# A change to a kernel

A Trainium2 kernel in raw Bass. Each change is traced through the code before it is run; then its result is given, and at the end why.

## The inputs

The reference program's inputs, by name, type and shape:

~~~text
x: float32 [8, 512, 256]
condB_tauraws: float32 [8]
cond_256: float32 [8, 64]
condB_bn2: float32 [8]
cond_1024: float32 [8, 256]
itok_B_0_2: int32 [8]
L0_cond_tau_ctx: float32 []
L0_cond_Wg: float32 [256, 512]
L0_cond_bg: float32 [256]
L0_cond_Wn1: float32 [64, 256]
L0_cond_bn1: float32 [64]
L0_cond_Wsoma: float32 [256, 256]
L0_cond_bsoma: float32 [256]
L0_cond_Wtemp: float32 [256, 256]
L0_cond_btemp: float32 [256]
L0_cond_Wout: float32 [256, 256]
L0_cond_gamma: float32 [256]
L0_cond_beta: float32 [256]
L1_cond_expert_wi: float32 [4, 256, 1024]
L1_cond_expert_wo: float32 [4, 1024, 256]
L1_cond_share_wi: float32 [3, 256, 1024]
L1_cond_share_wo: float32 [3, 1024, 256]
L1_cond_gate_vecs: float32 [3, 4]
L1_cond_gate_w1: float32 [1024, 256]
L1_cond_gate_w2: float32 [256, 4]
~~~

## The kernel

This version passes the check below. Parts that the changes do not touch are left out, as marked.

~~~python
from contextlib import ExitStack
import numpy as np
import concourse.bass as bass
from concourse import mybir
ALU = mybir.AluOpType
ACT = mybir.ActivationFunctionType
F32 = mybir.dt.float32
F32R = mybir.dt.float32r
I32 = mybir.dt.int32
AX_X = mybir.AxisListType.X
P = 128
B, T, E = 8, 512, 256
CT = E // P
D = 8
# ... lines 15 to 22 left out
UF = F // 2
UT = UF // P
UNITS = FFNS * F // UF
TPF = F // P
SLOTS = FFNS * TPF
LAG = 2
NU = 4
TT = T // P
# ... lines 31 to 37 stand in the diff
    0.5: ["mod_hidden"], 1.5: ["soma"], 2.5: ["mod", "gate_hidden"], 4.5: ["wgate"],
    25.5: ["tgate"], 28.5: ["out"], 32: ["turn"],
}
PLAN_SCALAR = {
    1: ["mod_hidden"], 2: ["soma"], 3: ["mod"], 4: ["gate_exp"], 5.5: ["wgate"],
    24.5: ["temp_hi"], 26: ["tgate"], 27: ["sg_hi"], 29.5: ["ln_sqrt"], 33: ["turn"], 34.5: ["x2_hi"],
# ... lines 44 to 60 left out
FIRST_PLANS = {
# ... lines 62 to 74 left out
LAST_PLANS = {
    "sync": {47: ["store0"], 55.5: ["store1"]}, "tensor": {41.5: ["gate_hidden"]}, "scalar": {43: ["gate_exp"]},
    "vector": {40: ["gate_part"], 42: ["gate_logits"], 43.5: ["gate_soft", "final_scale"],
               44.5: ["final_early0"], 45: ["final_early1"], 45.5: ["final_early2"], 46: ["final_early3"],
# ... lines 79 to 88 stand in the diff
HALF = T // 2
LAST_PASSES = ((0, slice(0, T)), (1, slice(0, T)), (2, slice(0, T)), (3, slice(0, HALF)), (4, slice(0, HALF)),
               (4, slice(HALF, T)), (3, slice(HALF, T)))
LAST_SLOTS = len(LAST_PASSES) * TPF
AGAIN = LAST_SLOTS - TPF
EDGE = 16
# ... lines 95 to 105 left out
        orders = ([], [])
# ... lines 107 to 118 left out
def build(nc, x, w_ctx, params, types_row, types_all, shared_wi, shared_wo, expert_wi, expert_wo,
# ... lines 120 to 123 left out
    with ExitStack() as ctx:
        def sb(name, shape, dt=F32):
            return ctx.enter_context(nc.sbuf_tensor(name, shape, dt))
        def sem(name):
            return ctx.enter_context(nc.semaphore(name))
# ... lines 129 to 134 left out
        ex = sb("ex", [P, 2, 2, CT * UF])
        hid_hi = sb("hid_hi", [P, NU, T], F32R)
        hid_lo = sb("hid_lo", [P, NU, T], F32R)
        wc_hi = sb("wc_hi", [P, W_ALL], F32R)
        wc_lo = sb("wc_lo", [P, W_ALL], F32R)
        gw1 = sb("gw1", [P, 8, E])
        y = sb("y", [P, 5, CT, T])
        x2 = sb("x2", [P, 2, CT, T])
        ct_hi = sb("ct_hi", [P, CT, T], F32R)
        ct_lo = sb("ct_lo", [P, CT, T], F32R)
        x2_hi_all = sb("x2_hi_all", [P, 2 * CT * T + CT * EDGE], F32R)
        par = sb("par", [P, C_ALL])
# ... lines 147 to 149 left out
        alpha = sb("alpha", [P, D + 1])
        x2_lo_all = sb("x2_lo_all", [P, 2 * CT * T + CT * EDGE], F32R)
        xt = [sb(f"xt{i}", [P, CT, T]) for i in range(2)]
        xg_hi_all = sb("xg_hi_all", [P, CT, EDGE + T], F32R)
        xg_lo_all = sb("xg_lo_all", [P, CT, EDGE + T], F32R)
        temporal = sb("temporal", [P, CT, T])
        soma = sb("soma", [P, CT, T])
        gates = sb("gates", [P, CT, T])
        trace = sb("trace", [P, CT, T])
        modh = sb("modh", [P, T])
        modh_hi = sb("modh_hi", [P, T], F32R)
        modh_lo = sb("modh_lo", [P, T], F32R)
        mod = sb("mod", [D, T])
        modb = sb("modb", [P, 2, 2, T])
        normed = sb("normed", [P, TT, E])
        ident = sb("ident", [P, P])
        ones = sb("ones", [P, P])
        blend_w = sb("blend_w", [P, CT, D])
# ... lines 168 to 183 left out
        stats = sb("stats", [P, TT, 6])
        meanvar = sb("meanvar", [P, TT, 2])
        std = sb("std", [P, TT])
        rstd = sb("rstd", [P, TT])
        eps = sb("eps", [P, 1])
        warmth = sb("warmth", [P, 1])
        ps_up = [ctx.enter_context(nc.psum_tensor(f"ps_up{i}", [P, T], F32)) for i in range(NU)]
        ps_down = [ctx.enter_context(nc.psum_tensor(f"ps_down{i}", [P, T], F32)) for i in range(CT)]
        ps_aux = [ctx.enter_context(nc.psum_tensor(f"ps_aux{i}", [P, T], F32)) for i in range(2)]
        par_loaded = sem("par_loaded")
        types_loaded = sem("types_loaded")
        wc_loaded = sems("wc_loaded", len(W_PARTS))
        ident_loaded = sem("ident_loaded")
        consts_ready = sem("consts_ready")
        consts_chain = sem("consts_chain")
# ... lines 199 to 205 stand in the diff
        wi_landed = sems("wi_landed", 2)
# ... lines 207 to 225 left out
        x_loaded = sems("x_loaded", 2)
# ... lines 227 to 231 left out
        modh_split = sem("modh_split")
        mod_ready = sem("mod_ready")
# ... lines 234 to 252 left out
        x2_ready = sem("x2_ready")
# ... lines 254 to 269 left out
        warm = sem("warm")
        open_hidden = sem("open_hidden")
        open_modh = sem("open_modh")
        open_mod = sem("open_mod")
        open_wgate = sem("open_wgate")
        open_wsig = sem("open_wsig")
        open_soma = sem("open_soma")
        open_select = sem("open_select")
        open_spread = sem("open_spread")
        open_modb = sems("open_modb", D // 2)
        open_diag = sem("open_diag")
# ... lines 281 to 294 stand in the diff
        open_soma1 = sem("open_soma1")
        open_x1_split = sem("open_x1_split")
        open_x1_done = sem("open_x1_done")
        open_out = sem("open_out")
        open_stats = sem("open_stats")
        open_meanvar = sem("open_meanvar")
        open_std = sem("open_std")
        open_rstd = sem("open_rstd")
# ... lines 303 to 308 stand in the diff
            return ap.bitcast(F32)
        def y_at(i, parity):
            return 4 if i == 1 and parity else i
        wi_hi, wi_lo = wi[:, :, 0, :], wi[:, :, 1, :]
# ... lines 313 to 318 stand in the diff
                       y[:, 1, :, :]]
        xg_hi, xg_lo = xg_hi_all[:, :, EDGE:EDGE + T], xg_lo_all[:, :, EDGE:EDGE + T]
# ... lines 321 to 328 stand in the diff
            return par[:, c + i:c + i + 1]
# ... lines 330 to 364 left out
        def _(sp):
# ... lines 366 to 428 left out
            def load_x(m):
                if m > 1:
                    sp.wait_ge(x2_ready, (m - 1) * 2)
                sp.dma_start(x_of(m).rearrange("p c t -> p (c t)"), x[m]).then_inc(x_loaded[m % 2], 16)
# ... lines 433 to 456 left out
            def beside(step, k, p):
# ... lines 458 to 463 left out
                elif step.startswith("modb"):
# ... lines 465 to 467 left out
                    if q >= 2:
                        sp.wait_ge(ema_in, (n - 1) * (2 * D) + 4 * (q - 1))
                    sp.dma_start(modb[:, q % 2, :, :], mod_scratch[2 * q:2 * q + 2, :].partition_broadcast(P))\
                        .then_inc(modb_loaded[q % 2], 16)
                elif step in ("store0", "store1"):
                    h = int(step[-1])
                    sp.wait_ge(final_mixed[h], (NS + 1 + h) * CT)
                    sp.dma_start(out[f].rearrange("p (c t) -> p c t", c=CT)[:, :, half(h)], x2[:, p.f_parity, :, half(h)])\
                        .then_inc(last_stored[h], 16)
                elif step == "store":
                    sp.wait_ge(mixed, f * 8 + 8)
# ... lines 479 to 486 stand in the diff
            load_raw_wi(0)
            load_raw_wo(0)
            load_raw_wi(1)
# ... lines 490 to 502 stand in the diff
            sp.wait_ge(types_loaded, 32)
# ... lines 504 to 510 left out
        def _(pe):
# ... lines 512 to 515 left out
            def up(b, at, parity, tokens=None, done=True, last=False):
                k, part = slot_of(at, last)
# ... lines 518 to 526 stand in the diff
                if j == 0 and b > 0 and at < SLOTS:
                    pe.wait_ge(wi_landed[u % 2], 16 * ((b - 1) * (UNITS // 2) + u // 2 + 1))
                if j == 0 and at >= AGAIN:
                    pe.wait_ge(again_loaded[u % 2], 64)
                ps = ps_up[at % NU][:, tokens]
                def weights(c):
                    if at >= AGAIN:
                        return [w[:, c, j * P:(j + 1) * P] for w in again_wi[u % 2]]
                    cols = slice(c * UF + j * P, c * UF + (j + 1) * P)
# ... lines 536 to 541 stand in the diff
                    pe.wait_ge(open_x2_split, 1)
                elif k == 0 and tokens.stop == T:
                    pe.wait_ge(x2_split, b + 1)
                for c in range(CT):
                    mm = pe.matmul(ps, weights(c)[0], x2_lo[:, parity, c, tokens], start=False, stop=c == CT - 1)
                if done:
                    mm.then_inc(up_done, 1)
            def down(b, at, last=False):
                k, tokens = slot_of(at, last)
# ... lines 551 to 587 left out
            def modulation(ps):
                at = slice(W_N2, W_N2 + P)
                pe.matmul(ps, wc_hi[:, at], modh_hi[:, :], start=True, stop=False)
                return pe.matmul(ps, wc_hi[:, at], modh_lo[:, :], start=False, stop=True)
# ... lines 592 to 599 left out
            def gate_product(ps, m, xh, xl):
                for i, (w, c, back) in enumerate(((W_SUM, 0, 0), (W_GATE, 0, 1), (W_GATE, 1, 1), (W_SUM, 1, 0))):
                    at = slice(w + c * E + m * P, w + c * E + (m + 1) * P)
                    tokens = slice(EDGE - back, EDGE - back + T)
                    mm = product(ps[:, :], wc_hi[:, at], wc_lo[:, at], xh[:, c, tokens], xl[:, c, tokens], i == 0, i == 3)
                return mm
            def beside(step, k, p):
# ... lines 607 to 620 left out
                elif step == "mod":
                    if n == 1:
                        pe.wait_ge(open_soma1, CT)
                    pe.wait_ge(modh_split, n + 1)
                    if later(p.aux[1]["mod"]):
                        pe.wait_ge(aux_free[1], p.aux[1]["mod"])
                    modulation(ps_aux[1][:, :]).then_inc(aux_ready[1], 1)
                elif step == "wgate":
                    xh, xl = (xg_hi_all, xg_lo_all) if n > 1 else (x1_hi_all, x1_lo_all)
                    for m in range(CT):
                        if later(p.aux[m]["wgate"]):
# ... lines 632 to 637 stand in the diff
                        if later(p.aux[m]["tgate"]):
                            pe.wait_ge(aux_free[m], p.aux[m]["tgate"])
                        for c in range(CT):
                            pe.matmul(ps_aux[m][:, :], wc_hi[:, at[m][c]], ct_hi[:, c, :], start=c == 0, stop=False)
                            pe.matmul(ps_aux[m][:, :], wc_lo[:, at[m][c]], ct_hi[:, c, :], start=False, stop=False)
                    pe.wait_ge(temp_split, n)
                    for m in range(CT):
                        for c in range(CT):
                            mm = pe.matmul(ps_aux[m][:, :], wc_hi[:, at[m][c]], ct_lo[:, c, :], start=False, stop=c == CT - 1)
                        mm.then_inc(aux_ready[m], 1)
# ... lines 648 to 671 left out
                elif step == "gate_hidden":
# ... lines 673 to 675 left out
                    pe.matmul(ps_aux[0][:, 0:E], ones[:, :], gpart[:, :], start=True, stop=True).then_inc(aux_ready[0], 1)
            def context(ps, w, xh, xl, start, stop, m=0):
                at = slice(w + m * P, w + (m + 1) * P)
                return product(ps, wc_hi[:, at], wc_lo[:, at], xh, xl, start, stop)
            def fill(place, bank=ps_down[0]):
                for _ in range(FILLERS[place]):
# ... lines 682 to 706 stand in the diff
                    pe.matmul(ps_up[d][:, :], select[:, d, :], mod[:, :], start=True, stop=True).then_inc(open_spread, 1)
                pe.wait_ge(wc_ready[2], 1)
                for m in range(CT):
                    for c in range(CT):
                        mm = context(ps_up[2 + m][:, :], W_SOMA + c * E, xg_hi[:, c, :], xg_lo[:, c, :], c == 0,
# ... lines 712 to 767 stand in the diff
            def hi(out_ap, in_ap):
                return act.activation(out_ap, in_ap, ACT.Copy)
            def both(t):
                return t[:, :, :]
            def wi_round(u):
                act.wait_ge(wi_loaded[u % 2], 16 * (u // 2 + 1))
                if u > 1:
                    act.wait_ge(up_done, (u - 1) * UT)
                if u > 1:
                    act.wait_ge(wi_kept[u % 2], 16 * (u // 2))
                hi(wi_hi[:, u % 2, :], raw_wi[:, u % 2, :]).then_inc(wi_hi_ready, 1)
            def wo_round(u):
                act.wait_ge(wo_loaded[u % 2], 16 * (u // 2 + 1))
                if u > 1:
                    act.wait_ge(down_done, (u - 1) * UT)
# ... lines 783 to 790 stand in the diff
                act.wait_ge(up_done, b * SLOTS + (k + 1))
                if later(b * SLOTS + (k + 1 - NU)):
                    act.wait_ge(down_done, b * SLOTS + (k + 1 - NU))
                act.activation(hid_hi[:, k % NU, tokens], ps_up[k % NU][:, tokens], ACT.Relu).then_inc(hid_hi_ready, 1)
# ... lines 795 to 805 left out
            def mixture(b, k, parity, last):
                if k % TPF == 0 and 0 < k < SLOTS:
                    read_out(b, k // TPF - 1, parity)
                if k + LAG < (LAST_SLOTS if last else SLOTS):
                    relu(b, k + LAG, last)
                elif not last:
                    relu(b + 1, k + LAG - SLOTS)
                m = k // 4
                if b == 0 and k % 4 == 0 and m + 1 < UNITS:
# ... lines 815 to 820 stand in the diff
                n, f = p.n, p.f
                if step == "next_x_hi":
                    act.wait_ge(x_loaded[(n + 1) % 2], ((n + 1) // 2 + 1) * 16)
                    hi(both(xg_hi), both(x_of(n + 1))).then_inc(x_hi_ready, 1)
                elif step == "soma":
                    for c in range(CT):
                        act.wait_ge(aux_ready[c], p.aux[c]["soma"] + 1)
# ... lines 828 to 871 left out
            def fetch_table(function):
                act.activation(warmth[:, :], eps[:, :], function).then_inc(warm, 1)
            def opening():
# ... lines 875 to 877 left out
                for c in range(CT):
                    act.activation(blend_w[:, c, :], par[:, C_BLEND + c * D:C_BLEND + (c + 1) * D], ACT.Exp,
                                   bias=soft[:, c:c + 1], accum_out=soft[:, 2 + c:3 + c]).then_inc(alpha_exp, 1)
                for t in range(TYPES):
                    act.activation(pairs[:, t, :], par[:, C_GV + t * NE:C_GV + (t + 1) * NE], ACT.Exp,
                                   bias=soft[:, 4 + t:5 + t], scale=10.0, accum_out=soft[:, 7 + t:8 + t])\
                        .then_inc(alpha_exp, 1)
                act.wait_ge(x_loaded[0], 16)
                hi(both(xg_hi), both(x_of(0))).then_inc(x_hi_ready, 1)
# ... lines 887 to 958 stand in the diff
            relu(0, 1)
            drive("scalar", mixture, beside)
        @block.vector
        def _(dve):
            def lo(out_ap, in_ap, hi_ap):
                return dve.tensor_tensor(out_ap, in_ap, f32(hi_ap), ALU.subtract)
            def both(t):
                return t[:, :, :]
# ... lines 967 to 971 left out
            def wi_rest(u):
                dve.wait_ge(wi_hi_ready, u + 1)
                lo(wi_lo[:, u % 2, :], raw_wi[:, u % 2, :], wi_hi[:, u % 2, :]).then_inc(wi_ready, 1)
# ... lines 975 to 990 left out
            def shared_gate_part(b, parity):
                dve.wait_ge(y_ready, b * 8 + 6)
                for i, q in enumerate((2, 3, 4, 5, 6, 7)):
# ... lines 994 to 996 left out
                    else:
                        dve.wait_ge(gate_part, b * 8 + i)
                        last = dve.scalar_tensor_tensor(gpart[:, :], gw1[:, q, :], first, gpart[:, :], ALU.mult, ALU.add)
                    last.then_inc(gate_part, 1)
            def mixture(b, k, parity, last):
                if k == 0 and b > 0:
                    add_expert_b(b - 1, slice(0, T), experts_ready)
                if k + LAG < (LAST_SLOTS if last else SLOTS):
                    relu_lo(b, k + LAG, last)
                elif not last:
                    relu_lo(b + 1, k + LAG - SLOTS)
                if b == 0 and k % 4 == 1 and (k + 3) // 4 < UNITS:
# ... lines 1009 to 1014 stand in the diff
                    expert_weights()
# ... lines 1016 to 1197 left out
            def blend_weights():
                dve.wait_ge(alpha_exp, 1 + CT)
                step(dve.reciprocal(soft[:, 13:15], soft[:, 2:4]))
                sync()
                for c in range(CT):
                    dve.tensor_scalar(blend_w[:, c, :], blend_w[:, c, :], soft[:, 13 + c:14 + c], None, ALU.mult)\
                        .then_inc(blend_ready, 1)
# ... lines 1205 to 1224 left out
            def open_gated(c):
                dve.wait_ge(open_wsig, c + 1)
                dve.tensor_tensor(gates[:, c, :], gates[:, c, :], x_of(0)[:, c, :], ALU.mult).then_inc(gated_ready, 1)
            def open_input(d, c):
                if d >= len(open_traces):
                    dve.wait_ge(open_sum, (d - len(open_traces) + 1) * CT)
                if d < OPEN_SPREAD:
                    dve.wait_ge(open_spread, d + 1)
                    modulation = ps_up[d][:, :]
                else:
                    dve.wait_ge(open_modb[d // 2], 16)
                    modulation = open_modulation[:, d // 2, d % 2, :]
# ... lines 1237 to 1251 stand in the diff
                last.then_inc(open_meanvar, 1)
            def open_norm_out(h):
                dve.wait_ge(open_std, h + 1)
                dve.reciprocal(rstd[:, 2 * h:2 * h + 2], std[:, 2 * h:2 * h + 2]).then_inc(open_rstd, 1)
                dve.wait_ge(open_meanvar, h + 1)
# ... lines 1257 to 1274 stand in the diff
                dve.wait_ge(x_hi_ready, 1)
                lo(both(xg_lo), both(x_of(0)), both(xg_hi)).then_inc(x_ready, 1)
                dve.wait_ge(wc_loaded[1], 16)
                to_x, to_ctx = slice(W_GATE, W_SUM), slice(W_SUM, W_SOMA)
                dve.tensor_tensor(raw_wc[:, to_ctx], raw_wc[:, to_x], raw_wc[:, to_ctx], ALU.add).then_inc(open_weights, 1)
                dve.tensor_scalar(raw_wc[:, to_x], raw_wc[:, to_x], alpha[:, D:D + 1], -1.0, ALU.mult, ALU.mult)\
                    .then_inc(open_weights, 1)
                dve.wait_ge(wc_hi_ready, 1)
                lo(wc_lo[:, 0:W_N2], raw_wc[:, 0:W_N2], wc_hi[:, 0:W_N2])
                at = slice(W_N2, W_N2 + P)
                lo(wc_hi[H1:P, at], raw_wc[H1:P, at], wc_hi[H1:P, at]).then_inc(wc_ready[0], 1)
                for i, at in enumerate((to_ctx, to_x)):
# ... lines 1287 to 1308 stand in the diff
                open_input(0, 1)
                for c in range(CT):
                    open_input(1, c)
                open_scan(0, 1)
                for d in range(1, D):
# ... lines 1314 to 1342 stand in the diff
                open_residual(0)
# ... lines 1344 to 1399 left out
    w_ctx = np.concatenate([
        rows(np.tile(a["L0_cond_Wn1"].T, (1, 2))), padded(np.tile(a["cond_256"].T, (2, 1)), P, P), rows(a["L0_cond_Wg"].T),
        rows(a["L0_cond_Wsoma"].T), rows(a["L0_cond_Wtemp"].T), rows(a["L0_cond_Wout"].T)], axis=1)
# ... lines 1403 to 1436 left out
~~~

## The check

Each version is built for the chip and then run in the instruction-level simulator with its race detector on. The run must end, and the outputs must be finite and agree with the reference within bounds. A version can fail by a data race, a semaphore race, a deadlock, NaN or inf, wrong values, a read of memory that it has not written, or a refusal by the build. The simulator fills memory that was never written with NaN and refuses most reads of bytes that still belong to an earlier tile.

## Change 1, to the kernel above

~~~diff
--- before.py
+++ after.py
@@ -31,7 +31,7 @@
 LN_EPS = 1e-5
 W_N1, W_N2, W_GATE, W_SUM, W_SOMA, W_TEMP, W_OUT, W_ALL = np.cumsum(
     [0, CT * P, P, CT * E, CT * E, CT * E, CT * E, CT * E]).tolist()
-W_PARTS = (slice(0, W_GATE), slice(W_GATE, W_SOMA), slice(W_SOMA, W_ALL))
+W_PARTS = (slice(0, W_GATE), slice(W_GATE, W_SOMA), slice(W_SOMA, W_TEMP), slice(W_TEMP, W_ALL))
 (C_BG, C_BSOMA, C_BTEMP, C_GAMMA, C_BETA, C_BN1, C_BN2, C_BLEND, C_TAU, C_GV, C_ALL) = np.cumsum(
     [0, CT, CT, CT, CT, CT, 1, 1, CT * D, D + 1, TYPES * NE]).tolist()
 PLAN_TENSOR = {
@@ -79,10 +79,11 @@
                47.5: ["final_late0"], 48.5: ["final_late1"], 49.5: ["final_late2"], 50.5: ["final_expert_b"],
                55.5: ["final_expert_a"]}, "gpsimd": {},
 }
-FILLERS = {"x": 20, "temp": 11, "out": 2, "normed1": 4}
+FILLERS = {"x": 7, "out": 6, "normed0": 6}
 OPEN_SPREAD = 2
-TILE_ROUNDS = {20: 2, 21: 3, 31: 4, 32: 5, 42: 6, 43: 7}
-TILE_RESTS = {2: 0, 3: 1, 26: 2, 27: 3, 33: 4, 34: 5, 44: 6, 45: 7}
+TILE_ROUNDS = {2: 0, 3: 1, 20: 2, 21: 3, 32: 4, 33: 5, 42: 6, 43: 7}
+TILE_RESTS = {3: 0, 4: 1, 26: 2, 27: 3, 33: 4, 34: 5, 44: 6, 45: 7}
+LATE_WEIGHTS_ROUND, LATE_WEIGHTS_REST = 1, 2
 GATE_PART_SLOT = 31
 FIRST_GATE_PART_SLOT = 38
 MIX_ORDER = (1, 2, 3, 0)
@@ -199,7 +200,6 @@
         alpha_exp = sem("alpha_exp")
         blend_ready = sem("blend_ready")
         wc_hi_ready = sem("wc_hi_ready")
-        wc_hi_last = sem("wc_hi_last")
         wc_ready = sems("wc_ready", len(W_PARTS))
         wi_loaded = sems("wi_loaded", 2)
         wo_loaded = sems("wo_loaded", 2)
@@ -281,14 +281,10 @@
         open_in_dve = sem("open_in_dve")
         open_trace = sem("open_trace")
         open_sum = sem("open_sum")
-        open_temp = sem("open_temp")
-        open_temp_hi = sem("open_temp_hi")
-        open_temp_split = sem("open_temp_split")
+        open_total = sem("open_total")
         open_tgate = sem("open_tgate")
         open_tsig = sem("open_tsig")
         open_sg = sem("open_sg")
-        open_sg_hi = sem("open_sg_hi")
-        open_sg_split = sem("open_sg_split")
         open_weights = sem("open_weights")
         open_pre = sem("open_pre")
         open_x1_hi = sem("open_x1_hi")
@@ -303,6 +299,7 @@
         open_normed = sem("open_normed")
         open_turn = sem("open_turn")
         open_base = sem("open_base")
+        open_resid = sem("open_resid")
         open_x2_hi = sem("open_x2_hi")
         open_x2_split = sem("open_x2_split")
         def f32(ap):
@@ -313,6 +310,7 @@
         wo_hi, wo_lo = wo[:, :, 0, :], wo[:, :, 1, :]
         select = gpart[0:D, :].rearrange("d (s p) -> d s p", s=OPEN_SPREAD)
         raw_wc = y[:, :, :, :].rearrange("p i c t -> p (i c t)")
+        late_wc = ex[:, 1, 0, :]
         open_modulation = y[:, 1:5, :, :]
         diag = gw1[:, :, :].rearrange("p k e -> p (k e)")
         open_traces = [trace[:, :, :], temporal[:, :, :], x2[:, 0, :, :], x2[:, 1, :, :], y[:, 0, :, :],
@@ -321,8 +319,11 @@
         x2_hi, x2_lo = (t[:, 0:2 * CT * T].rearrange("p (n c t) -> p n c t", n=2, c=CT) for t in (x2_hi_all, x2_lo_all))
         x1_hi_all, x1_lo_all = (t[:, CT * T:].rearrange("p (c t) -> p c t", c=CT) for t in (x2_hi_all, x2_lo_all))
         x1_hi, x1_lo = x1_hi_all[:, :, EDGE:EDGE + T], x1_lo_all[:, :, EDGE:EDGE + T]
+        open_total_of = open_traces[3]
         def x_of(n):
             return xt[n % 2][:, :, :]
+        def raw_part(i):
+            return late_wc if i == 3 else raw_wc[:, W_PARTS[i]]
         def half(h):
             return slice(h * HALF, (h + 1) * HALF)
         def col(c, i=0):
@@ -479,8 +480,8 @@
                     sp.dma_start(out[f], x2[:, p.f_parity, :, :].rearrange("p c t -> p (c t)")).then_inc(out_stored, 16)
             sp.dma_start(par[:, :], params).then_inc(par_loaded, 16)
             load_x(0)
-            for i, part in enumerate(W_PARTS):
-                sp.dma_start(raw_wc[:, part], w_ctx[0][:, part]).then_inc(wc_loaded[i], 16)
+            for i in range(3):
+                sp.dma_start(raw_part(i), w_ctx[0][:, W_PARTS[i]]).then_inc(wc_loaded[i], 16)
             sp.dma_start(ident[:, :], w_ctx[1][:, 0:P]).then_inc(ident_loaded, 16)
             sp.dma_start(types_sb[:, :], types_row).then_inc(types_loaded, 16)
             sp.dma_start(types_b[:, :], types_all).then_inc(types_loaded, 16)
@@ -490,13 +491,14 @@
             sp.wait_ge(mod_ready, 1)
             sp.dma_start(mod_scratch, mod[:, :]).then_inc(mod_stored, 16)
             sp.wait_ge(mod_stored, 16)
-            for i in range(len(W_PARTS)):
+            for i in range(3):
                 sp.wait_ge(wc_ready[i], 1)
             for q in range(OPEN_SPREAD // 2, D // 2):
                 sp.dma_start(open_modulation[:, q, :, :], mod_scratch[2 * q:2 * q + 2, :].partition_broadcast(P))\
                     .then_inc(open_modb[q], 16)
+            load_x(1)
+            sp.dma_start(raw_part(3), w_ctx[0][:, W_PARTS[3]]).then_inc(wc_loaded[3], 16)
             load_raw_wo(1)
-            load_x(1)
             sp.wait_ge(open_sum, (D - 1) * CT)
             sp.dma_start(gw1[:, :, :].rearrange("p k e -> p (k e)"), gate_w1).then_inc(gw1_loaded, 16)
             sp.dma_start(gw2[:, :, :].rearrange("p k e -> p (k e)"), gate_w2).then_inc(gw2_loaded, 16)
@@ -518,9 +520,7 @@
                 opens = tokens is not None
                 tokens = tokens or part
                 u, j = k // UT, k % UT
-                if opens and k == 0:
-                    pe.wait_ge(open_x2_hi, 1 if tokens.start == 0 else 2)
-                elif k == 0 and tokens.stop == T:
+                if k == 0 and tokens.stop == T and not opens:
                     pe.wait_ge(x2_hi_ready, b)
                 if j == 0 and b == 0:
                     pe.wait_ge(wi_ready, u + 1)
@@ -536,6 +536,8 @@
                     return wi_hi[:, u % 2, cols], wi_lo[:, u % 2, cols]
                 for c in range(CT):
                     w_hi, w_lo = weights(c)
+                    if opens and k == 0:
+                        pe.wait_ge(open_x2_hi, tokens.start // HALF * CT + c + 1)
                     pe.matmul(ps, w_hi, x2_hi[:, parity, c, tokens], start=c == 0, stop=False)
                     pe.matmul(ps, w_lo, x2_hi[:, parity, c, tokens], start=False, stop=False)
                 if opens and k == 0 and tokens.start == 0:
@@ -632,6 +634,8 @@
                             pe.wait_ge(aux_free[m], p.aux[m]["wgate"])
                         gate_product(ps_aux[m], m, xh, xl).then_inc(aux_ready[m], 1)
                 elif step == "tgate":
+                    if n == 1:
+                        pe.wait_ge(wc_ready[3], 1)
                     pe.wait_ge(temp_hi_ready, n)
                     at = [[slice(W_TEMP + c * E + m * P, W_TEMP + c * E + (m + 1) * P) for c in range(CT)] for m in range(CT)]
                     for m in range(CT):
@@ -682,25 +686,66 @@
                     pe.matmul(bank[:, 0:P], ones[:, :], ones[:, :], start=True, stop=True)
             def next_x_terms(bank, w, m):
                 pe.wait_ge(open_x1_split, 1)
-                pe.wait_ge(open_tsig, 2 + 2 * m)
+                if w == W_N1:
+                    pe.wait_ge(open_total, 2 * CT)
+                else:
+                    pe.wait_ge(open_tsig, m + 1)
                 stride = P if w == W_N1 else E
                 for c in range(CT):
                     mm = context(bank[:, :], w + c * stride, x1_hi[:, c, :], x1_lo[:, c, :], c == 0, c == CT - 1, m)
                 return mm
+            def trace_sum(d):
+                for c in range(CT):
+                    at = d * CT + c
+                    pe.wait_ge(open_diag, at + 1)
+                    pe.wait_ge(open_trace, at + 1)
+                    pe.matmul(ps_down[c][:, :], diag[:, at * P:(at + 1) * P], open_traces[d % len(open_traces)][:, c, :],
+                              start=(d == 0), stop=(d == D - 2)).then_inc(open_sum, 1)
+            def open_gate(h):
+                for c in range(CT):
+                    pe.wait_ge(open_total, h * CT + c + 1)
+                    for m in range(CT):
+                        mm = pe.matmul((ps_aux, ps_up)[h][m][:, half(h)], late_wc[:, c * E + m * P:c * E + (m + 1) * P],
+                                       open_total_of[:, c, half(h)], start=c == 0, stop=c == CT - 1)
+                        if c == CT - 1:
+                            mm.then_inc(open_tgate, 1)
+            def open_project(h):
+                for c in range(CT):
+                    pe.wait_ge(open_sg, h * CT + c + 1)
+                    for t in range(2):
+                        mm = pe.matmul(ps_up[2 + h][:, t * E:(t + 1) * E], gates[:, c, (2 * h + t) * P:(2 * h + t + 1) * P],
+                                       late_wc[:, CT * E + c * E:CT * E + (c + 1) * E], start=c == 0 and t == 0,
+                                       stop=c == CT - 1 and t == 1)
+                mm.then_inc(open_out, 1)
+            def open_turn_back(h):
+                bank = (ps_up[0], ps_down[0])[h]
+                pe.wait_ge(open_tsig, 2 * CT)
+                for t in range(2):
+                    pe.wait_ge(open_normed, 2 * h + t + 1)
+                    for c in range(CT):
+                        mm = pe.transpose(bank[:, c * HALF + t * P:c * HALF + (t + 1) * P],
+                                          normed[:, 2 * h + t, c * P:(c + 1) * P], ident[:, :])
+                mm.then_inc(open_turn, 1)
             def opening():
                 pe.wait_ge(consts_ready, 1)
                 fill("x")
+                pe.wait_ge(wc_loaded[0], 16)
+                pe.wait_ge(x_loaded[0], 16)
+                for c in range(CT):
+                    mm = pe.matmul(ps_up[0][:, :], raw_wc[:, W_N1 + c * P:W_N1 + (c + 1) * P], x_of(0)[:, c, :], start=c == 0,
+                                   stop=c == CT - 1)
+                mm.then_inc(open_hidden, 1)
+                for i, (w, c, back) in enumerate(((W_SUM, 0, 0), (W_GATE, 0, 1), (W_GATE, 1, 1), (W_SUM, 1, 0))):
+                    pe.wait_ge(open_weights, 1 + back)
+                    mm = pe.matmul(ps_aux[0][:, back:T], raw_wc[:, w + c * E:w + c * E + P], x_of(0)[:, c, 0:T - back],
+                                   start=i == 0, stop=i == 3)
+                mm.then_inc(open_wgate, 1)
                 pe.wait_ge(wc_ready[0], 1)
+                pe.wait_ge(modh_split, 1)
+                modulation(ps_up[1][:, :]).then_inc(open_mod, 1)
                 pe.wait_ge(x_ready, 1)
-                for c in range(CT):
-                    mm = context(ps_up[0][:, :], W_N1 + c * P, xg_hi[:, c, :], xg_lo[:, c, :], c == 0, c == CT - 1)
-                mm.then_inc(open_hidden, 1)
                 pe.wait_ge(wc_ready[1], 1)
-                for m in range(CT):
-                    gate_product(ps_aux[m], m, xg_hi_all, xg_lo_all).then_inc(open_wgate, 1)
-                    if m == 0:
-                        pe.wait_ge(modh_split, 1)
-                        modulation(ps_up[1][:, :]).then_inc(open_mod, 1)
+                gate_product(ps_aux[1], 1, xg_hi_all, xg_lo_all).then_inc(open_wgate, 1)
                 pe.wait_ge(open_select, OPEN_SPREAD)
                 pe.wait_ge(mod_ready, 1)
                 for d in range(OPEN_SPREAD):
@@ -712,56 +757,25 @@
                                      c == CT - 1, m)
                     mm.then_inc(open_soma, 1)
                 for d in range(D - 1):
-                    for c in range(CT):
-                        at = d * CT + c
-                        pe.wait_ge(open_diag, at + 1)
-                        pe.wait_ge(open_trace, at + 1)
-                        pe.matmul(ps_down[c][:, :], diag[:, at * P:(at + 1) * P],
-                                  open_traces[d % len(open_traces)][:, c, :], start=(d == 0), stop=(d == D - 2))\
-                            .then_inc(open_sum, 1)
-                fill("temp", ps_up[0])
-                for m in range(CT):
-                    at = [slice(W_TEMP + c * E + m * P, W_TEMP + c * E + (m + 1) * P) for c in range(CT)]
-                    for c in range(CT):
-                        pe.wait_ge(open_temp_hi, c + 1)
-                        pe.matmul(ps_aux[m][:, :], wc_hi[:, at[c]], ct_hi[:, c, :], start=c == 0, stop=False)
-                        pe.matmul(ps_aux[m][:, :], wc_lo[:, at[c]], ct_hi[:, c, :], start=False, stop=False)
-                    for c in range(CT):
-                        pe.wait_ge(open_temp_split, c + 1)
-                        mm = pe.matmul(ps_aux[m][:, :], wc_hi[:, at[c]], ct_lo[:, c, :], start=False, stop=c == CT - 1)
-                    mm.then_inc(open_tgate, 1)
+                    trace_sum(d)
+                pe.wait_ge(ident_loaded, 16)
+                pe.wait_ge(wc_loaded[3], 16)
+                open_gate(0)
+                open_gate(1)
+                fill("out")
+                open_project(0)
+                next_x_terms(ps_down[1], W_N1, 0).then_inc(open_x1_done, 1)
+                open_project(1)
                 next_x_terms(ps_aux[0], W_SOMA, 0).then_inc(open_x1_done, 1)
-                fill("out")
-                for h in range(2):
-                    pe.wait_ge(open_sg_hi, 3 + h)
-                    places = [(t, c, slice((2 * h + t) * P, (2 * h + t + 1) * P), slice(W_OUT + c * E, W_OUT + (c + 1) * E))
-                              for t in range(2) for c in range(CT)]
-                    for t, c, tok, at in places:
-                        bank = ps_up[h][:, t * E:(t + 1) * E]
-                        pe.matmul(bank, xg_hi[:, c, tok], wc_hi[:, at], start=t == 0 and c == 0, stop=False)
-                        pe.matmul(bank, xg_hi[:, c, tok], wc_lo[:, at], start=False, stop=False)
-                    pe.wait_ge(open_sg_split, 3 + h)
-                    for t, c, tok, at in places:
-                        mm = pe.matmul(ps_up[h][:, t * E:(t + 1) * E], xg_lo[:, c, tok], wc_hi[:, at], start=False,
-                                       stop=t == 1 and c == CT - 1)
-                    mm.then_inc(open_out, 1)
-                pe.wait_ge(ident_loaded, 16)
-                for h in range(2):
-                    if h == 0:
-                        next_x_terms(ps_aux[1], W_SOMA, 1).then_inc(open_x1_done, 1)
-                    else:
-                        next_x_terms(ps_down[1], W_N1, 0).then_inc(open_x1_done, 1)
-                        fill("normed1")
-                    pe.wait_ge(open_normed, h + 1)
-                    for c in range(CT):
-                        for t in range(2):
-                            mm = pe.transpose(ps_up[2 + h][:, c * HALF + t * P:c * HALF + (t + 1) * P],
-                                              normed[:, 2 * h + t, c * P:(c + 1) * P], ident[:, :])
-                    mm.then_inc(open_turn, 1)
+                open_turn_back(0)
+                fill("normed0", ps_up[1])
+                for k in range(LAG):
+                    up(0, k, 0, half(0), done=False)
+                open_turn_back(1)
+                next_x_terms(ps_aux[1], W_SOMA, 1).then_inc(open_x1_done, 1)
+                for k in range(LAG):
+                    up(0, k, 0, half(1), done=True)
             opening()
-            for h in range(2):
-                for k in range(LAG):
-                    up(0, k, 0, half(h), done=(h == 1))
             drive("tensor", mixture, beside)
         @block.scalar
         def _(act):
@@ -783,8 +797,13 @@
                 if u > 1:
                     act.wait_ge(wo_kept[u % 2], 16 * (u // 2))
                 hi(wo_hi[:, u % 2, :], raw_wo[:, u % 2, :]).then_inc(wo_hi_ready, 1)
+            def late_weights_round():
+                act.wait_ge(wc_loaded[3], 16)
+                hi(wc_hi[:, W_PARTS[3]], late_wc).then_inc(wc_hi_ready, 1)
             def tile_round(j):
                 act.wait_ge(ex_loaded[j % 2], 16 * (j // 2 + 1))
+                if j == 1:
+                    act.wait_ge(wc_ready[3], 1)
                 hi(ex[:, j % 2, 0, :].bitcast(F32R), ex[:, j % 2, 1, :]).then_inc(ex_hi_ready, 1)
             def relu(b, k, last=False):
                 tokens = slot_of(k, last)[1]
@@ -815,6 +834,8 @@
                     wo_round(m + 1)
                 if b == 0 and k % 4 == 2 and m + 2 < UNITS:
                     wi_round(m + 2)
+                if b == 0 and k == LATE_WEIGHTS_ROUND:
+                    late_weights_round()
                 if b * SLOTS + k in TILE_ROUNDS:
                     tile_round(TILE_ROUNDS[b * SLOTS + k])
             def beside(step, k, p):
@@ -887,72 +908,81 @@
                 act.wait_ge(wc_loaded[0], 16)
                 hi(wc_hi[:, W_PARTS[0]], raw_wc[:, W_PARTS[0]]).then_inc(wc_hi_ready, 1)
                 fetch_table(ACT.Gelu)
+                act.wait_ge(open_hidden, 1)
+                act.activation(modh[:, :], ps_up[0][:, :], ACT.Gelu, bias=col(C_BN1)).then_inc(open_modh, 1)
                 for i, at in enumerate((slice(W_SUM, W_SOMA), slice(W_GATE, W_SUM))):
                     act.wait_ge(open_weights, i + 1)
                     hi(wc_hi[:, at], raw_wc[:, at]).then_inc(wc_hi_ready, 1)
-                act.wait_ge(open_hidden, 1)
-                act.activation(modh[:, :], ps_up[0][:, :], ACT.Gelu, bias=col(C_BN1)).then_inc(open_modh, 1)
                 act.wait_ge(open_modh, 1)
                 hi(modh_hi[:, :], modh[:, :]).then_inc(modh_hi_ready, 1)
                 act.wait_ge(warm, 1)
                 fetch_table(ACT.Sigmoid)
-                for c in range(CT):
-                    if c == 1:
-                        act.wait_ge(open_mod, 1)
-                        act.activation(mod[:, :], ps_up[1][0:D, :], ACT.Sigmoid, bias=par[0:D, C_BN2:C_BN2 + 1])\
-                            .then_inc(mod_ready, 1)
-                    act.wait_ge(open_pre, c + 1)
-                    act.activation(gates[:, c, :], gates[:, c, :], ACT.Sigmoid, bias=col(C_BG, c)).then_inc(open_wsig, 1)
-                act.wait_ge(blend_ready, CT)
-                act.wait_ge(ident_loaded, 16)
-                for d in range(D - 1):
+                act.wait_ge(wc_loaded[2], 16)
+                hi(wc_hi[:, W_PARTS[2]], raw_wc[:, W_PARTS[2]]).then_inc(wc_hi_ready, 1)
+                act.wait_ge(open_pre, 1)
+                act.activation(gates[:, 0, :], gates[:, 0, :], ACT.Sigmoid, bias=col(C_BG, 0)).then_inc(open_wsig, 1)
+                act.wait_ge(open_mod, 1)
+                act.activation(mod[:, :], ps_up[1][0:D, :], ACT.Sigmoid, bias=par[0:D, C_BN2:C_BN2 + 1]).then_inc(mod_ready, 1)
+                wi_round(0)
+                act.wait_ge(open_pre, 2)
+                act.activation(gates[:, 1, :], gates[:, 1, :], ACT.Sigmoid, bias=col(C_BG, 1)).then_inc(open_wsig, 1)
+                def open_soma_out(c):
+                    act.wait_ge(open_soma, c + 1)
+                    act.activation(soma[:, c, :], ps_up[2 + c][:, :], ACT.Gelu, bias=col(C_BSOMA, c))
+                def diagonals(d):
                     for c in range(CT):
                         at = d * CT + c
                         act.activation(diag[:, at * P:(at + 1) * P], ident[:, :], ACT.Copy, scale=blend_w[:, c, d:d + 1])\
                             .then_inc(open_diag, 1)
-                for c in range(CT):
-                    act.wait_ge(open_soma, c + 1)
-                    act.activation(soma[:, c, :], ps_up[2 + c][:, :], ACT.Gelu, bias=col(C_BSOMA, c))
+                def next_x_round():
+                    act.wait_ge(x_loaded[1], 16)
+                    hi(both(x1_hi), both(x_of(1))).then_inc(open_x1_hi, 1)
+                act.wait_ge(blend_ready, CT)
+                act.wait_ge(ident_loaded, 16)
+                for d in range(D - 1):
+                    diagonals(d)
                 act.wait_ge(warm, 2)
+                fetch_table(ACT.Gelu)
+                for c in range(CT):
+                    open_soma_out(c)
+                next_x_round()
+                act.wait_ge(warm, 3)
                 fetch_table(ACT.Sigmoid)
-                wi_round(0)
-                act.wait_ge(x_loaded[1], 16)
-                hi(both(x1_hi), both(x_of(1))).then_inc(open_x1_hi, 1)
                 wo_round(0)
                 wi_round(1)
-                for j in range(2):
-                    tile_round(j)
-                for c in range(CT):
-                    act.wait_ge(open_temp, c + 1)
-                    hi(ct_hi[:, c, :], open_traces[(D - 1) % len(open_traces)][:, c, :]).then_inc(open_temp_hi, 1)
-                for c in range(CT):
+                def base(c):
                     act.activation(x2[:, 0, c, :], x_of(0)[:, c, :], ACT.Identity, bias=col(C_BETA, c)).then_inc(open_base, 1)
-                for c in range(CT):
-                    act.wait_ge(open_tgate, c + 1)
-                    for h in range(2):
-                        act.activation(gates[:, c, half(h)], ps_aux[c][:, half(h)], ACT.Sigmoid, bias=col(C_BTEMP, c))\
+                def open_temporal_gate(h):
+                    for m in range(CT):
+                        act.wait_ge(open_tgate, h * CT + m + 1)
+                        act.activation(gates[:, m, half(h)], (ps_aux, ps_up)[h][m][:, half(h)], ACT.Sigmoid, bias=col(C_BTEMP, m))\
                             .then_inc(open_tsig, 1)
-                    for h in range(2):
-                        act.wait_ge(open_sg, 2 * c + h + 1)
-                        hi(xg_hi[:, c, half(h)], gates[:, c, half(h)]).then_inc(open_sg_hi, 1)
-                act.wait_ge(warm, 3)
-                fetch_table(ACT.Sqrt)
-                def x2_round(h):
-                    act.wait_ge(x2_ready, h + 1)
-                    hi(x2_hi[:, 0, :, half(h)], x2[:, 0, :, half(h)]).then_inc(open_x2_hi, 1)
-                for h in range(2):
+                def open_root(h):
                     act.wait_ge(open_meanvar, h + 1)
                     act.activation(std[:, 2 * h:2 * h + 2], meanvar[:, 2 * h:2 * h + 2, 1], ACT.Sqrt, bias=eps[:, :])\
                         .then_inc(open_std, 1)
+                def x2_round(h):
+                    for c in range(CT):
+                        act.wait_ge((open_resid, x2_ready)[c], h + 1)
+                        hi(x2_hi[:, 0, c, half(h)], x2[:, 0, c, half(h)]).then_inc(open_x2_hi, 1)
+                open_temporal_gate(0)
+                base(0)
+                open_temporal_gate(1)
+                act.wait_ge(warm, 4)
+                fetch_table(ACT.Sqrt)
+                open_root(0)
+                base(1)
+                open_root(1)
                 x2_round(0)
-                act.wait_ge(warm, 4)
+                act.wait_ge(warm, 5)
                 fetch_table(ACT.Gelu)
                 x2_round(1)
-                act.wait_ge(open_x1_done, 3)
+                act.wait_ge(open_x1_done, 1)
                 act.activation(modh[:, :], ps_down[1][:, :], ACT.Gelu, bias=col(C_BN1)).then_inc(open_modh, 1)
                 act.wait_ge(open_modh, 2)
                 hi(modh_hi[:, :], modh[:, :]).then_inc(modh_hi_ready, 1)
                 for c in range(CT):
+                    act.wait_ge(open_x1_done, 2 + c)
                     act.activation(soma[:, c, :], ps_aux[c][:, :], ACT.Gelu, bias=col(C_BSOMA, c)).then_inc(open_soma1, 1)
             opening()
             relu(0, 0)
@@ -1009,6 +1039,9 @@
                     wo_rest((k + 3) // 4)
                 if b == 0 and k % 4 == 3 and (k + 5) // 4 < UNITS:
                     wi_rest((k + 5) // 4)
+                if b == 0 and k == LATE_WEIGHTS_REST:
+                    dve.wait_ge(wc_hi_ready, 5)
+                    lo(wc_lo[:, W_PARTS[3]], late_wc, wc_hi[:, W_PARTS[3]]).then_inc(wc_ready[3], 1)
                 if b * SLOTS + k in TILE_RESTS:
                     tile_rest(TILE_RESTS[b * SLOTS + k])
                 if b == 0 and k == 1:
@@ -1237,15 +1270,30 @@
                 dve.wait_ge(gated_ready, c + 1)
                 dve.scalar_tensor_tensor(open_traces[d % len(open_traces)][:, c, :], modulation, 0.5, gates[:, c, :],
                                          ALU.add, ALU.mult).then_inc(open_in_dve, 1)
-            def open_scan(d, c):
+            def open_scan(d, c, tokens=slice(0, T)):
                 buf = open_traces[d % len(open_traces)]
                 dve.wait_ge(open_in_dve, d * CT + c + 1)
-                dve.tensor_tensor_scan(buf[:, c, :], alpha[:, d:d + 1].broadcast_to([P, T]), buf[:, c, :], 0.0,
-                                       ALU.mult, ALU.add).then_inc(open_trace, 1)
+                first = 0.0
+                if tokens.start:
+                    dve.wait_ge(open_trace, d * CT + c + 1)
+                    first = buf[:, c, tokens.start - 1:tokens.start]
+                dve.tensor_tensor_scan(buf[:, c, tokens], alpha[:, d:d + 1].broadcast_to([P, tokens.stop - tokens.start]),
+                                       buf[:, c, tokens], first, ALU.mult, ALU.add).then_inc(open_trace, 1)
+            def open_total_add(h, c):
+                d = D - 1
+                dve.wait_ge(open_trace, d * CT + h * CT + c + 1)
+                dve.wait_ge(open_sum, (D - 2) * CT + c + 1)
+                dve.wait_ge(blend_ready, CT)
+                dve.scalar_tensor_tensor(open_total_of[:, c, half(h)], open_traces[d % len(open_traces)][:, c, half(h)],
+                                         blend_w[:, c, d:d + 1], ps_down[c][:, half(h)], ALU.mult, ALU.add)\
+                    .then_inc(open_total, 1)
+            def open_somatic(h, c):
+                dve.wait_ge(open_tsig, h * CT + c + 1)
+                dve.tensor_tensor(gates[:, c, half(h)], gates[:, c, half(h)], soma[:, c, half(h)], ALU.mult).then_inc(open_sg, 1)
             def open_norm_in(h):
                 dve.wait_ge(open_out, h + 1)
                 for t in range(2):
-                    dve.bn_stats(stats[:, 2 * h + t, :], ps_up[h][:, t * E:(t + 1) * E]).then_inc(open_stats, 1)
+                    dve.bn_stats(stats[:, 2 * h + t, :], ps_up[2 + h][:, t * E:(t + 1) * E]).then_inc(open_stats, 1)
                 for t in range(2):
                     dve.wait_ge(open_stats, 2 * h + t + 1)
                     last = dve.bn_aggr(meanvar[:, 2 * h + t, :], stats[:, 2 * h + t, :])
@@ -1257,18 +1305,17 @@
                 dve.wait_ge(open_rstd, h + 1)
                 for t in range(2):
                     at = 2 * h + t
-                    last = dve.tensor_scalar(normed[:, at, :], ps_up[h][:, t * E:(t + 1) * E], meanvar[:, at, 0:1],
-                                             rstd[:, at:at + 1], ALU.subtract, ALU.mult)
-                last.then_inc(open_normed, 1)
+                    dve.tensor_scalar(normed[:, at, :], ps_up[2 + h][:, t * E:(t + 1) * E], meanvar[:, at, 0:1],
+                                      rstd[:, at:at + 1], ALU.subtract, ALU.mult).then_inc(open_normed, 1)
             def open_residual(h):
-                dve.wait_ge(open_base, CT)
                 dve.wait_ge(open_turn, h + 1)
                 for c in range(CT):
-                    last = dve.scalar_tensor_tensor(x2[:, 0, c, half(h)], ps_up[2 + h][:, c * HALF:(c + 1) * HALF],
-                                                    col(C_GAMMA, c), x2[:, 0, c, half(h)], ALU.mult, ALU.add)
-                last.then_inc(x2_ready, 1)
+                    dve.wait_ge(open_base, c + 1)
+                    dve.scalar_tensor_tensor(x2[:, 0, c, half(h)], (ps_up[0], ps_down[0])[h][:, c * HALF:(c + 1) * HALF],
+                                             col(C_GAMMA, c), x2[:, 0, c, half(h)], ALU.mult, ALU.add)\
+                        .then_inc((open_resid, x2_ready)[c], 1)
             def open_x2_lo(h):
-                dve.wait_ge(open_x2_hi, h + 1)
+                dve.wait_ge(open_x2_hi, (h + 1) * CT)
                 return lo(x2_lo[:, 0, :, half(h)], x2[:, 0, :, half(h)], x2_hi[:, 0, :, half(h)])
             def opening():
                 maxima_and_decays()
@@ -1287,22 +1334,21 @@
                     dve.wait_ge(wc_hi_ready, 2 + i)
                     last = lo(wc_lo[:, at], raw_wc[:, at], wc_hi[:, at])
                 last.then_inc(wc_ready[1], 1)
-                dve.wait_ge(wc_loaded[2], 16)
-                dve.tensor_copy(wc_hi[:, W_PARTS[2]], raw_wc[:, W_PARTS[2]]).then_inc(wc_hi_last, 1)
-                dve.wait_ge(wc_hi_last, 1)
-                lo(wc_lo[:, W_PARTS[2]], raw_wc[:, W_PARTS[2]], wc_hi[:, W_PARTS[2]]).then_inc(wc_ready[2], 1)
                 dve.wait_ge(modh_hi_ready, 1)
                 lo(modh_lo[:, :], modh[:, :], modh_hi[:, :]).then_inc(modh_split, 1)
+                blend_weights()
                 dve.wait_ge(ident_loaded, 16)
                 for d in range(OPEN_SPREAD):
                     dve.tensor_scalar(select[:, d, :], ones[0:D, :], ident[0:D, d:d + 1], None, ALU.mult)\
                         .then_inc(open_select, 1)
-                blend_weights()
                 dve.wait_ge(open_wgate, 1)
                 gate_scan(0).then_inc(open_pre, 1)
+                dve.wait_ge(wc_hi_ready, 4)
+                lo(wc_lo[:, W_PARTS[2]], raw_wc[:, W_PARTS[2]], wc_hi[:, W_PARTS[2]]).then_inc(wc_ready[2], 1)
                 open_gated(0)
                 dve.wait_ge(open_wgate, 2)
                 gate_scan(1).then_inc(open_pre, 1)
+                wi_rest(0)
                 open_input(0, 0)
                 open_scan(0, 0)
                 open_gated(1)
@@ -1314,29 +1360,23 @@
                     if d + 1 < D:
                         for c in range(CT):
                             open_input(d + 1, c)
-                    for c in range(CT):
-                        open_scan(d, c)
-                total = open_traces[(D - 1) % len(open_traces)]
-                for c in range(CT):
-                    dve.wait_ge(open_trace, (D - 1) * CT + c + 1)
-                    dve.wait_ge(open_sum, (D - 2) * CT + c + 1)
-                    dve.wait_ge(blend_ready, CT)
-                    dve.scalar_tensor_tensor(total[:, c, :], total[:, c, :], blend_w[:, c, D - 1:D], ps_down[c][:, :],
-                                             ALU.mult, ALU.add).then_inc(open_temp, 1)
-                for c in range(CT):
-                    dve.wait_ge(open_temp_hi, c + 1)
-                    lo(ct_lo[:, c, :], total[:, c, :], ct_hi[:, c, :]).then_inc(open_temp_split, 1)
+                    if d < D - 1:
+                        for c in range(CT):
+                            open_scan(d, c)
+                open_scan(D - 1, 0, half(0))
+                open_scan(D - 1, 1, half(0))
+                open_scan(D - 1, 0, half(1))
+                open_total_add(0, 0)
+                open_total_add(0, 1)
+                open_scan(D - 1, 1, half(1))
+                open_total_add(1, 0)
+                open_total_add(1, 1)
+                for c in range(CT):
+                    open_somatic(0, c)
                 dve.wait_ge(open_x1_hi, 1)
                 lo(x1_lo, x_of(1), x1_hi).then_inc(open_x1_split, 1)
                 for c in range(CT):
-                    for h in range(2):
-                        dve.wait_ge(open_tsig, 2 * c + h + 1)
-                        dve.tensor_tensor(gates[:, c, half(h)], gates[:, c, half(h)], soma[:, c, half(h)], ALU.mult)\
-                            .then_inc(open_sg, 1)
-                    for h in range(2):
-                        dve.wait_ge(open_sg_hi, 2 * c + h + 1)
-                        lo(xg_lo[:, c, half(h)], gates[:, c, half(h)], xg_hi[:, c, half(h)]).then_inc(open_sg_split, 1)
-                wi_rest(0)
+                    open_somatic(1, c)
                 open_norm_in(0)
                 open_norm_out(0)
                 open_norm_in(1)
~~~

### Trace

1. Inventory, in diff order.
- `W_PARTS` gains a fourth part, columns `W_TEMP` to `W_ALL`. `FILLERS`, `TILE_ROUNDS` and `TILE_RESTS` change, and late round and rest slots 1 and 2 are added.
- Semaphores `wc_hi_last`, `open_temp*` and `open_sg_hi/split` go; `open_total` and `open_resid` come.
- `late_wc = ex[:, 1, 0, :]`, `open_total_of = open_traces[3]`, and `raw_part` are new.
- Sync: three parts early; then x1, part 3 and wo 1.
- `up`: `open_x2_hi` is awaited per channel block. The tgate step waits on `wc_ready[3]`.
- PE opening: raw fp32 products, `open_gate`, `open_project`, `open_turn_back`, and `up` placed between the two turns.
- ACT: table order, late round, `base` and `x2_round` per c.
- DVE: late rest, half scans, half totals, per-c residual increments.

2. Shape of `late_wc`. `k % 4` and `UT` give UF = 512, so `CT*UF` = 1024. Part 3 is 2 * CT * E = 1024 columns. They match.

3. Does `tile_round(1)` overwrite `ex[:, 1, 0, :]` too early? ACT copies it at slot 1 and DVE takes the rest at slot 2, adding to `wc_ready[3]`. ACT writes the tile at slot 3 after `act.wait_ge(wc_ready[3], 1)`. The PE reads in `open_gate` and `open_project` precede `open_out`, which leads through DVE to `x2_ready` and ACT. Ordered.

4. `wc_hi_ready` counts: part 0 is 1, SUM 2, GATE 3, part 2 is 4, late part 5. DVE waits 1, 2, 3, 4, 5. The tgate wait on `wc_ready[3]` covers the later use of both late weights on PE's queue.

5. Raw weights in `y`. PE reads W_N1 after `wc_loaded[0]`, SUM after `open_weights` 1 and GATE after 2, matching DVE's two increments. Could the modulation DMA overwrite them? It follows `mod_ready`, which follows `open_mod`, whose matmul is issued after the raw products; the Trainium skill's TensorE page states that matmuls complete in program order. DVE's write of `y[:, 0]` follows its `open_wgate` waits.

6. Opening cycle check. PE needs `modh_split`; DVE gives it after `modh_hi_ready`; ACT gives that after `open_hidden` and `open_weights` 2, neither of which needs more from PE. `mod_ready` needs `open_pre` 1, from `gate_scan(0)` after `open_wgate` 1. `open_pre` 2 needs `open_wgate` 2, which PE adds before waiting on `mod_ready`. No cycle here. Warm waits run 1, 2, 3, 4, 5 and each matches its preceding fetch.

7. Half scans. `open_trace` is 14 after d = 6. Then (c0,h0) makes 15, (c1,h0) 16, (c0,h1) 17, (c1,h1) 18. The second-half scans wait 15 and 16; the totals wait 15, 16, 17, 18. Each seed column 255 is therefore finished. The total goes to trace 3, `x2[:, 1]`, and `open_sum` 13 or 14 proves PE finished reading d = 3.

8. Temporal gate and projection. `open_gate(0)` writes `ps_aux[0..1]` and `open_gate(1)` writes `ps_up[0..1]`; totals 1..4 are awaited. ACT takes `open_tgate` 1..4. `open_project` sends `start` only on c = 0, t = 0: it clears the bank's bits, t = 1 then overwrites, and c = 1 adds. Both operands are fp32. `ps_up[2+h]` was read for soma before `open_tsig`, hence before `open_sg`.

9. Filler banks. `fill("out")` writes `ps_down[0]` after `open_total` 4, so DVE has finished its reads. `fill("normed0", ps_up[1])` follows `open_tsig` 4. The x1 terms take `ps_down[1]` after `open_total` 4, and `ps_aux[0]` and `ps_aux[1]` after `open_tsig` 1 and 2. All closed.

10. Turn-back banks. `open_turn_back(0)` puts all four transposes in `ps_up[0]`: c = 0 in columns 0..255, c = 1 in 256..511. `open_residual(0)` reads c = 0, adding to `open_resid`, then c = 1, adding to `x2_ready`.
What does `up(0, 0, 0, half(0))` target? `ps_up[0 % 4][:, 0:256]`, the same bank. Its first matmul waits on `pe.wait_ge(open_x2_hi, tokens.start // HALF * CT + c + 1)`, which is 1.

11. Who produces that 1? `x2_round(0)` with c = 0, after `act.wait_ge((open_resid, x2_ready)[c], h + 1)`, that is `open_resid` 1. This proves only that the c = 0 residual read is complete. DVE's c = 1 instruction still reads `ps_up[0][:, 256:512]`, and neither ACT nor PE has waited on `x2_ready` 1. PE may therefore write columns 0..255 on all four quadrants while DVE reads columns 256..511 of the same bank. The bytes are disjoint, but the Trainium skill's PSUM page says that disjoint columns in one bank and quadrant still collide and must be guarded by bank. The wait for c = 1, `open_x2_hi` 2, comes after two matmuls. The removed form used `ps_up[2+h]` for the transposes, so this overlap is new.

12. Do other waits on PE close it? `open_normed` 2, `open_tsig` 4 and `wi_ready` 1 all concern earlier work. `open_x2_split` is awaited after the hi products. None does. In practice ACT's copy of one half block takes about as long as DVE's c = 1 pass, so the clocks may hide the overlap, but no semaphore orders it.

13. The second half: the transposes go to `ps_down[0]` and `up` goes to `ps_up[0]` and `ps_up[1]`, so the banks differ there. For k = 1 of the first half, bank `ps_up[1]` has only fillers behind it.

14. Deadlock with `up` before `open_turn_back(1)`: PE waits on `open_x2_split` 1 before it transposes h = 1. DVE must issue `open_x2_lo(0)` before `open_residual(1)`. The lines after `open_residual(0)` are left out, so this stays open. ACT's order, `x2_round(0)` then `x2_round(1)`, fits.

15. ACT tail: `open_x1_done` 1 is N1, 2 is `ps_aux[0]`, 3 is `ps_aux[1]`; ACT waits 1, 2 and 3. Consistent.

16. Weighing. Counts, shapes and aliases hold. The one fault found is the unordered PE write and DVE read in bank `ps_up[0]`. The unseen order on DVE is a lesser risk of a hang. The forecast is a data race by PSUM bank conflict, with doubt over whether disjoint columns are flagged when the clocks keep them apart.

Verdict before the run: it fails with a data race (chance of passing: 42 in 100).

### Result

The version failed with a data race.

~~~text
PsumBankConflict: PSUM bank conflict (core 0): PE WRITE(ps_up0) and the earlier DVE READ(ps_up0) both use PSUM bank 0, partitions 0-31, and nothing orders them: the earlier instruction is DVE instruction #86 and engine PE is only synchronized with DVE instructions through #85.
Prior Instruction I-8469 : DVE TensorScalarPtr wait:S[open_base]>=2 out=[dt.float32@x2_set+512:[[2048, 128], [1, 256]]] in=[dt.float32@ps_up0_set+256:[[512, 128], [1, 256]], dt.float32@par_set+7:[[49, 128], [1, 1]], dt.float32@x2_set+512:[[2048, 128], [1, 256]]] op0=AluOpType.mult reverse0=False op1=AluOpType.add reverse1=False apply_transpose=False is_tensor_scalar_addr=False is_scalar_tensor_tensor=True is_tensor_tensor_scan=False negate_second_output=False  update:S[x2_ready]++1
Current Instruction I-961 :  PE Matmult wait:S[open_x2_hi]>=1 out=[dt.float32@ps_up0_set:[[512, 128], [1, 256]]] in=[dt.float32r@x2_hi_all_set:[[2080, 128], [1, 256]], dt.float32r@wi_set:[[4096, 128], [1, 128]]] start_tensor_calc=True stop_tensor_calc=False tile_size=(128, 128) tile_position=(0, 0) 
~~~

## Trying a fix

Steps 10 and 11 found this fault. The `open_x2_hi` >= 1 wait of I-961 leaves DVE #86, the `x2_ready` residual over `ps_up0_set+256`, unordered. Moving the h = 0 transposes to `ps_down[0]`, and h = 1 to `ps_up[2]`, separates the banks while keeping the per-channel start.

~~~diff
--- before.py
+++ after.py
@@ -719,5 +719,5 @@
                 mm.then_inc(open_out, 1)
             def open_turn_back(h):
-                bank = (ps_up[0], ps_down[0])[h]
+                bank = (ps_down[0], ps_up[2])[h]
                 pe.wait_ge(open_tsig, 2 * CT)
                 for t in range(2):
@@ -1312,5 +1312,5 @@
                 for c in range(CT):
                     dve.wait_ge(open_base, c + 1)
-                    dve.scalar_tensor_tensor(x2[:, 0, c, half(h)], (ps_up[0], ps_down[0])[h][:, c * HALF:(c + 1) * HALF],
+                    dve.scalar_tensor_tensor(x2[:, 0, c, half(h)], (ps_down[0], ps_up[2])[h][:, c * HALF:(c + 1) * HALF],
                                              col(C_GAMMA, c), x2[:, 0, c, half(h)], ALU.mult, ALU.add)\
                         .then_inc((open_resid, x2_ready)[c], 1)
~~~

`ps_up[0]` no longer holds data that DVE reads when `up` starts. `ps_down[0]` is free after `open_total` 4, and `ps_up[2]` after `open_normed` 2. Before slot 2 reuses `ps_up[2]`, PE waits for `open_x2_hi` 4, which follows `x2_ready` 2. The patch adds no wait or count. The main risk is the hidden DVE order behind `open_x2_split`, which could still hang, or another fault that the first message hid. Chance of passing: 85 in 100.

The patched version passed the check.

The pass bears out that moving the transposes and their residual reads takes the unordered pair out of `ps_up[0]`; the patched version was not run on a chip. It cures the fault without a new wait and gives up no overlap that the change introduced: `up` still starts on channel 0 alone. The h = 1 move to `ps_up[2]` was not tested apart from the h = 0 move. The hang that the forecast feared behind `open_x2_split` did not occur.

## Why change 1 failed

The deciding rule is in the Trainium skill's PSUM page: bank and quadrant count, not address. Before the change two things protected these lines. The transposes used `ps_up[2 + h]`, apart from the opening's `up` banks, and `open_x2_hi` rose only after both channels' residual reads.

A chip could be harmed: the same page reports a collision error and wrong read data if the accesses overlap in time. Whether these two would overlap was not run.

The trace in hindsight. Step 11 decided it, and the message bears it out. Step 13 is false in "bank `ps_up[1]` has only fillers behind it": `open_gate(1)` also wrote that bank with m = 1 and ACT read it for the sigmoid; `pe.wait_ge(open_tsig, 2 * CT)`, which is 4, protected it. Step 12's remark that the clocks may hide the overlap was a guess; the result settles that the checker flags unordered disjoint columns. Step 14 rested on left-out DVE lines; the patched version keeps PE's order there and passes, so the feared hang does not occur in it.

To carry over. When a wait is split per channel, check that every access by another engine to the PSUM bank and quadrants about to be rewritten is ordered before the rewrite, by the first, smaller count or by another wait, even if the columns are disjoint.
